# A change to a kernel

A Trainium2 kernel in raw Bass. Each change is traced through the code before it is run; then its result is given, and at the end why.

## The inputs

The reference program's inputs, by name, type and shape:

~~~text
x: float32 [3125, 128]
src: int32 [100000]
dst: int32 [100000]
edge_type_200: int32 [100000]
L0_gnn_rel_embed: float32 [200, 128]
L0_gnn_W_r1: float32 [128, 128]
L0_gnn_W_sl1: float32 [128, 128]
L0_gnn_W_el1: float32 [128, 128]
L0_gnn_W_r2: float32 [128, 128]
L0_gnn_W_sl2: float32 [128, 128]
L0_gnn_W_el2: float32 [128, 128]
L1_gnn_Wqk: float32 [128, 128]
L1_gnn_bqk: float32 [128]
L1_gnn_Wv: float32 [128, 128]
L1_gnn_bv: float32 [128]
L1_gnn_Wo: float32 [128, 128]
L1_gnn_bo: float32 [128]
L1_gnn_gamma: float32 [128]
L1_gnn_beta: float32 [128]
~~~

## The kernel

This version passes the check below. Parts that the changes do not touch are left out, as marked.

~~~python
from contextlib import ExitStack
import numpy as np
import concourse.bass as bass
from concourse import mybir
F32 = mybir.dt.float32
F16 = mybir.dt.float16
BF16 = mybir.dt.bfloat16
I32 = mybir.dt.int32
ALU = mybir.AluOpType
ACT = mybir.ActivationFunctionType
AX = mybir.AxisListType
N = 3125
E = 100000
D = 128
RELS = 200
NP = 125
NB = N // NP
TILES = E // NP
RH = 2
RL = RELS // RH
PL = NB + RH
EPS = 1e-5
SLOPE = (1.0 / 8.0 + 1.0 / 3.0) / 2.0
ROUND = 1.5 * 2.0**23
ROWS = 100
GT = 4
RT = TILES // ROWS
GROUPS = TILES // GT
PAD = 19
NS = N + PAD
LO = 126
LINES = ((0, 0), (15, -493), (32, -449), (50, -365))
BATCHES = (tuple((4, w) for w in (2, 3, 3, 3, 4, 4, 4, 5, 5, 5, 5, 6, 6, 6, 7, 7, 7, 7, 8, 8))
           + tuple((3, w) for w in (8, 9, 9, 9, 9, 10, 10, 10, 10, 11, 11, 11, 11, 11, 12, 12, 12, 12, 13, 13,
                                    14, 14, 14, 14, 14, 14, 15, 15, 15, 16, 16, 16, 16, 16, 16, 17, 17, 17, 17, 17)))
LONG = 20
WM = BATCHES[-1][1]
ONE_BANK = 95
SPANS = (18, 36)
def first_group(b):
    return sum(n for n, _ in BATCHES[:b])
def width(g):
    b = 0
    while first_group(b + 1) <= g:
        b += 1
    return BATCHES[b][1]
def start(g, t):
    a, b = LINES[t]
    return max(0, round((2 * a * g + b) / 1024)) if t else 0
def reach(g):
    w = width(g)
    assert all(start(g, t + 1) <= start(g, t) + w for t in range(GT - 1))
    return start(g, GT - 1) + w
assert all(reach(g) <= SPANS[g >= ONE_BANK] for g in range(GROUPS))
def view(base, at, rows, cols, dt):
    size = {F32: 4, I32: 4, F16: 2, BF16: 2}[dt]
    v = base[0:rows, at // 4:(at + cols * size) // 4]
    return v if dt == F32 else v.bitcast(dt)
def one_hot_bytes(b):
    n, w = BATCHES[b]
    return n * GT * (2 * LO + (NB * w + w % 2) + RH * w) * 2
HALF = tuple(max(one_hot_bytes(b) for b in range(len(BATCHES)) if b % 2 == 0 and (b < LONG) == early) for early in (True, False))
RING = max(b % 2 * HALF[b >= LONG] + one_hot_bytes(b) for b in range(len(BATCHES)))
def ring(work, b):
    n, w = BATCHES[b]
    tiles = n * GT
    at = b % 2 * HALF[b >= LONG]
    lo = view(work, at, NP, tiles * 2 * LO + 2, F16)
    at += tiles * 2 * LO * 2
    mw = NB * w + w % 2
    m = view(work, at, NP, tiles * mw, F16).rearrange("p (t c) -> p t c", t=tiles)
    at += tiles * mw * 2
    r = view(work, at, NP, tiles * RH * w, F16).rearrange("p (t c) -> p t c", t=tiles)
    return lo, m, r
def planes_of(g):
    return ((0, 0, PL),) if g < ONE_BANK else ((0, 0, 14), (1, 14, PL))
def within(nc, v, most):
    return nc.s_assert_within(v, 0, most, skip_runtime_bounds_check_because="the fields are clamped before they are packed")
LB = 2
CHUNKS = -(-NB // LB)
READY = (58, 82, 100, 115, 128, 140, 151, 162, 171, 180, 189, 197, 200)
FIRST_SLOT = 66
KEY_AT, X_AT, PART_AT, HEAD = 2112, 2500, 2760, 500
KEY_TILES = 48
MOVED = 44
KEY_GROUP, PART_GROUP, HEAD_CHUNK = 156, 165, 6
DIRECT = 10
def blocks_of(c):
    return min(LB, NB - c * LB)
def batch_of(g):
    b = 0
    while first_group(b + 1) <= g:
        b += 1
    return b
def plan():
    slots = [[] for _ in range(GROUPS + 1)]
    for c in range(CHUNKS):
        s0 = FIRST_SLOT if c == 0 else READY[c] + 3
        s1 = READY[c + 1] + 1 if c + 1 < CHUNKS else GROUPS
        s0, s1 = min(s0, GROUPS), min(s1, GROUPS)
        slots[s0].append(("own", c, 0))
        for j in range(NB):
            slots[s0 + 1 + (s1 - s0) * j // (NB + 1) if s0 < GROUPS else GROUPS].append(("sum", c, j))
        slots[s1].append(("self", c, 0))
        slots[s1].append(("rest", c, 0))
        slots[min(GROUPS, s1 + 2)].append(("agg", c, 0))
    at = {}
    for g, steps in enumerate(slots):
        for kind, c, j in steps:
            at[kind, c] = g
    assert all(at["agg", c] <= at["own", c + 1] for c in range(CHUNKS - 1))
    return slots, at
PARTS_B = NB * 3 * D * 2
HN_B = NB * D * 4
WORK = 41840 + 512
ORDER2 = tuple(range(2, CHUNKS - 1)) + (1, 0, CHUNKS - 1)
MOST_STEP = 25
def places_of_layers(work):
    found = {}
    at = 0
    def place(name, rows, cols, dt=F32, begin=None):
        nonlocal at
        at = at if begin is None else begin
        found[name] = view(work, at, rows, cols, dt)
        at += cols * {F32: 4, I32: 4, F16: 2, BF16: 2}[dt]
        at += -at % 4
        assert at <= WORK, name
    place("rel_parts", RL, RH * 3 * D, BF16, RING)
    place("wr", D, D)
    place("ws", D, 2 * D)
    place("ht", D, LB * NP)
    place("t1", NP, LB * D)
    place("t2", NP, LB * D)
    place("iota_h", NP, NB * WM + WM % 2, F16)
    place("carry", 128, 2 * 28, F16)
    place("places", 1, GROUPS, I32)
    place("ones_h", RL, 2, F16)
    place("degs", NP, NB)
    place("half", NP, 1)
    place("hn", 128, NB * D, F32, 0)
    place("parts", NP, NB * 3 * D, BF16)
    place("h_t2", D, LB * NP)
# ... lines 143 to 164 left out
def messages(nc, ctx, T, src, dst, rel, x, rel_embed, weights1, weights2, wqk_d, bqk_d, h_dram, h1_dram, heads, x2, h3):
    flat, counts, work, ident_h, small = T["counts_flat"], T["counts"], T["work"], T["ident_h"], T["small"]
    flat_b = flat[:, :].bitcast(BF16).rearrange("p (h d) -> p h d", d=NS)
    flat_f = flat[:, :].bitcast(F32).rearrange("p (h d) -> p h d", d=NS // 2)
    def sem(name):
        return ctx.enter_context(nc.semaphore(name))
    local = ExitStack()
    psum = local.enter_context(nc.psum_tensor("sums", [128, 8, 512], F32))
    key_ps = psum.rearrange("p (k b) c -> p k (b c)", b=2)
    P = places_of_layers(work)
# ... lines 175 to 179 left out
    def place(plane, at, rows, cols, dt):
        cells = cols * {F32: 2, I32: 2, F16: 1}[dt]
        v = flat[0:rows, plane * NS + at:plane * NS + at + cells]
        return v if dt == F16 else v.bitcast(dt)
    EDGES = E // ROWS
    dst_i, src_i, rel_i = (place(5 + a, 100, ROWS, EDGES, I32) for a in range(3))
# ... lines 186 to 194 left out
    def tiny(cols, dt=F32):
        nonlocal small_at
        small_at += 2 * cols
        return place(16, small_at - 2 * cols, ROWS, cols, dt)
    base, tb, nx, starts = (tiny(RT) for _ in range(4))
    group_i = tiny(RT, I32)
    gb, after, room, limit, least, w_c = (tiny(2) for _ in range(6))
# ... lines 202 to 211 left out
    def parts1(c):
        at = PART_AT if c < HEAD_CHUNK else 0
        return flat_b[0:NP, 0:NB, at:at + 3 * D].rearrange("p j (s f) -> p j s f", s=3)
    def key_plane(b):
        return b // 3 if b < LONG else 7 + (b - LONG) // 4
    def keys_of(b):
        t = BATCHES[b][0] * GT
        if b < MOVED:
            piece = counts[0:NP, key_plane(b), KEY_AT:KEY_AT + 8 * KEY_TILES].rearrange("p (a t k) -> p a t k", a=2, k=4)
            i = (b % 3 if b < LONG else (b - LONG) % 4) * t
            return piece[:, 0, i:i + t, :], piece[:, 1, i:i + t, :]
        piece = counts[0:NP, b - MOVED, 3 * D:3 * D + 8 * t].rearrange("p (a t k) -> p a t k", a=2, k=4)
        return piece[:, 0], piece[:, 1]
    KEY_PIECES = ((0, 1, 48, 0), (1, 5, 48, 48), (6, 1, 32, 288), (7, 10, 48, 320))
    def key_copy(k, piece):
        p0, n, t, t0 = KEY_PIECES[piece]
        out = counts[0:NP, p0:p0 + n, KEY_AT:KEY_AT + 8 * KEY_TILES].rearrange("p n (a t k) -> p n a t k", a=2, k=4)
        out = out[:, :, k % 2, 0:t, k // 2 * 2:k // 2 * 2 + 2]
        got = key_ps[0:NP, k, t0:t0 + n * t].rearrange("p (n t) -> p n t", n=n)[:, :, :, None].broadcast_to([NP, n, t, 2])
        return out, got
# ... lines 232 to 243 left out
    own_done, ht_out, self_done, self_taken, sums_done, agg_out, agg_done = (
        sem("m_" + n) for n in ("own_done", "ht_out", "self_done", "self_taken", "sums_done", "agg_out", "agg_done"))
    iso_set, norm_set, y_step, y_done, h1_out = (sem("m_" + n) for n in ("iso_set", "norm_set", "y_step", "y_done", "h1_out"))
    put_out, parts_moved, keys_moved, heads_in = (sem(n) for n in ("put_out", "parts_moved", "keys_moved", "heads_in"))
    hn_in = [sem(f"hn_in{i}") for i in range(4)]
    rounded2, parts2_ready = sem("rounded2"), sem("parts2_ready")
    slots, at_slot = plan()
    PIECES2 = ((0, 5), (5, 10), (10, 15), (15, 20), (20, 22), (22, 24), (24, 25))
    assert PIECES2[3][1] == DIRECT * LB
    piece_of = lambda j: next(i for i, (j0, j1) in enumerate(PIECES2) if j < j1)
    SCALED = 34
    ROUNDS = ((40, 45, 50, 55, 60), (48, 53, 58, 63, 68))
    RESTS = ((12, 13, 14, 16, 17), (14, 15, 16, 18, 19))
    R = {n: sem("r_" + n) for n in ("begin", "edges", "ramp", "prep", "hot", "used", "block_sum", "block_out", "again", "deg", "deg_step",
                                    "root", "hn_in", "rounded", "parts", "turned", "turned_out", "summed", "summed_out", "self", "el", "agg",
                                    "step", "chunk", "rounded2", "parts2")}
    r_at = HN_B
    def r_place(rows, cols, dt):
        nonlocal r_at
        v = view(work, r_at, rows, cols, dt)
        r_at += cols * 4
        assert r_at <= PARTS_B + HN_B
        return v
# ... lines 267 to 276 left out
    PLANES = ((0, NB, node, NP), (NB, PL, kind, RL))
    FULL = NB // LB
    r_chunks = lambda eng, f: (f(0, LB), eng_loop(eng, f), f(FULL, NB - FULL * LB))
    def eng_loop(eng, f):
        with eng.Fori(1, FULL) as c:
            f(c, LB)
    def again_sp(sp):
        sp.wait_ge(R["begin"], 1)
        with nc.allow_non_contiguous_dma("the second path loads the edges one by one"):
            for t, v in ((node_i, src), (dest_i, dst), (type_i, rel)):
                sp.dma_start(t, v.rearrange("(t p) -> p t", p=NP)).then_inc(R["edges"], 16)
        sp.dma_start(hn[0:NP, :], h_dram).then_inc(R["hn_in"], 16)
    def again_pool(pool):
        pool.wait_ge(R["begin"], 1)
        pool.iota(ramp_i, pattern=[[1, NP]], base=0, channel_multiplier=0).then_inc(R["ramp"], 1)
    def again_pe(pe):
# ... lines 293 to 308 left out
        def chunk(c, nb):
# ... lines 310 to 331 left out
            for b in range(nb):
                last = pe.matmul(r_agg[:, b, :], r_aggt[:, b * NP:(b + 1) * NP], wr, start=True, stop=True)
            last.then_inc(R["agg"], 1)
        r_chunks(pe, chunk)
        pe.wait_ge(R["parts2"], 10)
# ... lines 337 to 345 left out
        def chunk(c, nb):
            act.wait_ge(R["turned"], c + 1)
            act.copy(r_ht[:, 0:nb * NP], r_h[:, 0:nb * NP]).then_inc(R["turned_out"], 1)
            act.wait_ge(R["summed"], c + 1)
            act.copy(r_aggt[:, 0:nb * NP], r_g[:, 0:nb * NP]).then_inc(R["summed_out"], 1)
            act.wait_ge(R["self"], c + 1)
            for b in range(nb):
                act.mul(t1[:, b, :], r_self[:, b, 1, :], iso[:, bass.ds(c * LB + b, 1)]).then_inc(R["el"], 1)
# ... lines 354 to 360 left out
    def again_dve(dve):
# ... lines 362 to 392 left out
        def split(rounded, ready):
            for i in range(5):
                v = slice(5 * i, 5 * i + 5)
                dve.wait_ge(R[rounded], 2 * i + 1)
                dve.tensor_tensor(hn_n[:, v, :], hn_n[:, v, :], parts[:, v, 0, :], ALU.subtract).then_inc(R[ready], 1)
                dve.wait_ge(R[rounded], 2 * i + 2)
                dve.tensor_tensor(parts[:, v, 2, :], hn_n[:, v, :], parts[:, v, 1, :], ALU.subtract).then_inc(R[ready], 1)
        split("rounded", "parts")
        def chunk(c, nb):
            per = 2 * LB
            dve.wait_ge(R["el"], c * LB + nb)
            for b in range(nb):
                dve.scalar_tensor_tensor(t1[:, b, :], r_self[:, b, 0, :], some[:, bass.ds(c * LB + b, 1)], t1[:, b, :], ALU.mult, ALU.add).then_inc(R["step"], 1)
            dve.wait_ge(R["agg"], c + 1)
            dve.wait_ge(R["step"], c * per + nb)
            for b in range(nb):
                dve.scalar_tensor_tensor(t1[:, b, :], r_agg[:, b, :], norm[:, bass.ds(c * LB + b, 1)], t1[:, b, :], ALU.mult, ALU.add).then_inc(R["step"], 1)
            dve.wait_ge(R["step"], c * per + 2 * nb)
            t = t1[:, 0:nb, :]
            dve.scalar_tensor_tensor(hn_n[:, bass.ds(c * LB, nb), :], t, SLOPE, t, ALU.mult, ALU.max).then_inc(R["chunk"], 1)
# ... lines 413 to 421 left out
    L = {n: sem("l2_" + n) for n in ("wts", "ident", "turned", "turned_out", "summed", "summed_out", "self", "el", "agg", "step", "chunk", "x_in",
                                     "last_in", "x2_ready", "x2_out", "x2_last", "h3_ready", "h3_out", "h3_last", "var", "root", "h3_turned",
                                     "h3_t_out", "qk", "power")}
    LAST = CHUNKS - 1
    cells = lambda c: slice(c * LB * NP, c * LB * NP + blocks_of(c) * NP)
    x_of = lambda i: x_last if i == LAST else xc
    by_block = lambda v, c: v[cells(c), :].rearrange("(b p) f -> p b f", p=NP)
    with nc.Block() as block:
        @block.sync
        def _(sp):
# ... lines 432 to 446 left out
            def store(c):
                sp.wait_ge(y_done, c + 1)
                sp.dma_start(h1_dram[:, c * LB * D:(c + 1) * LB * D], t1.rearrange("p b f -> p (b f)")).then_inc(h1_out, 16)
            store(0)
# ... lines 451 to 463 left out
            for i in range(5):
                v = slice(5 * i, 5 * i + 5)
                sp.dma_start(counts[0:NP, v, 0:3 * D], counts[0:NP, v, PART_AT:PART_AT + 3 * D]).then_inc(parts_moved, 16)
            for c in range(3, DIRECT):
                store(c)
            sp.wait_ge(ring_free, len(BATCHES))
            sp.wait_ge(h1_out, 16 * DIRECT)
            for i, (j0, j1) in enumerate(PIECES2[:4]):
                sp.dma_start(hn[0:NP, j0 * D:j1 * D], h1_dram[:, j0 * D:j1 * D]).then_inc(hn_in[i], 16)
# ... lines 473 to 481 left out
            with sp.If_ne(flag, 0):
                sp.wait_ge(heads_in, 16 * 5)
                again_sp(sp)
                sp.wait_ge(R["parts2"], 10)
            sp.wait_ge(put, 2 * GROUPS)
            sp.wait_ge(agg_done, CHUNKS)
            for t, v in zip((wr, ws[:, 0:D], ws[:, D:]), weights2):
# ... lines 489 to 491 left out
            sp.dma_start(x_last, by_block(x, LAST)).then_inc(L["last_in"], 16)
            sp.wait_ge(y_done, CHUNKS)
            for i, c in enumerate(ORDER2[:-1]):
                if i:
# ... lines 496 to 511 left out
        def _(pool):
            steps = [0]
            def link(ins):
                steps[0] += 1
                ins.then_inc(pool_step, 1)
                pool.wait_ge(pool_step, steps[0])
            def by_group(tile, values):
                link(pool.memset(tile, values[-1][1]))
                for (_, v), (g, _) in reversed(list(zip(values, values[1:]))):
                    link(pool.affine_select(out=tile, in_=tile, compare_op=ALU.is_ge, fill=float(v), base=-g,
                                            pattern=[[1, 2]], channel_multiplier=2))
# ... lines 523 to 559 left out
            with pool.If_ne(flag, 0):
                again_pool(pool)
                pool.wait_ge(R["parts2"], 10)
            pool.wait_ge(put, 2 * GROUPS)
            pool.wait_ge(norm_set, CHUNKS)
            pool.memset(ident, 0.0).then_inc(L["ident"], 1)
# ... lines 566 to 575 left out
        def _(dve):
            steps = [0]
            def link(ins):
                steps[0] += 1
                ins.then_inc(prep, 1)
                dve.wait_ge(prep, steps[0])
# ... lines 582 to 585 left out
            dve.wait_ge(tables_done, 1)
            link(dve.tensor_tensor(gb, by_tile(base)[:, :, 0], limit, ALU.min))
            link(dve.tensor_tensor(by_tile(tb), by_tile(starts), over(gb), ALU.add))
            dve.wait_ge(next_in, 16)
            link(dve.tensor_copy(after[:, 0:1], gb[:, 1:2]))
            link(dve.tensor_copy(after[:, 1:2], nxt_i))
            link(dve.tensor_tensor(after, after, gb, ALU.subtract))
            link(dve.tensor_tensor(after, after, room, ALU.min))
            link(dve.tensor_scalar(after, after, 0.0, None, ALU.max))
            dve.scalar_tensor_tensor(words, after, 4096.0, gb, ALU.mult, ALU.add).then_inc(words_done, 1)
# ... lines 596 to 616 left out
                link(dve.tensor_scalar(bad[:, 1:2], dst_i[:, EDGES - 1:], nx[:, RT - 1:], None, ALU.is_gt))
                at = 2 + 2 * RT
                every = lambda v: v.rearrange("p (c e) -> p c e", e=MOST_STEP)[:, :, 0]
                link(dve.memset(bad[:, at:at + 1], 0.0))
                dve.wait_ge(dst_2_in, 16)
                link(dve.tensor_tensor(same, every(dst_i[0:ROWS - 2, :]), every(dst_2), ALU.is_equal))
                link(dve.tensor_reduce(bad[0:ROWS - 2, at:at + 1], same, AX.X, ALU.max))
                link(dve.tensor_tensor(nx, nx, tb, ALU.subtract))
                link(dve.tensor_tensor(by_tile(bad[:, 2:2 + RT]), by_tile(nx), over(w_c), ALU.is_ge))
                link(dve.tensor_tensor(bad[:, 2 + RT:2 + 2 * RT], base, tb, ALU.is_lt))
                link(dve.tensor_tensor(bad[:, at + 1:at + 3], by_tile(base)[:, :, 0], limit, ALU.is_gt))
                dve.wait_ge(outside_set, 3)
                link(dve.tensor_tensor(bad[:, at + 3:at + 5], by_tile(base)[:, :, 0], least, ALU.is_lt))
                link(dve.memset(bad[:, at + 5:], 0.0))
                link(dve.tensor_scalar(bad[0:1, at + 5:], base[0:1, 0:1], 0.0, None, ALU.is_gt))
                dve.tensor_reduce(T["outside"][0:ROWS, :], bad, AX.X, ALU.max).then_inc(outside_ready, 1)
            for k in (0, 2):
                dve.wait_ge(keys_turned, k + 1)
                dve.tensor_copy(*key_copy(k, 0)).then_inc(first_keys, 1)
            def statistics():
                dve.wait_ge(x_in, 16 * 5)
                for j in range(NB):
                    last = dve.bn_stats(stat[:, j, :], xs[:, j, :])
                link(last)
                dve.tensor_copy(mark, stat[0:1, 0, 0:1])
                for j in range(NB):
                    dve.bn_aggr(mv[:, j, :], stat[:, j, :]).then_inc(stats_done, 1)
            def relations():
                dve.wait_ge(rel_in, 16)
                for s in range(3):
                    dve.tensor_copy(rel_parts[:, :, s, :], rel_f).then_inc(rel_step, 1)
                    dve.wait_ge(rel_step, 2 * s + 1)
                    dve.tensor_tensor(rel_f, rel_f, rel_parts[:, :, s, :], ALU.subtract).then_inc(rel_step, 1)
                    dve.wait_ge(rel_step, 2 * s + 2)
            parts_t = parts1(0)
            def ending(c):
                nb = blocks_of(c)
                dve.wait_ge(agg_done, c + 1)
                dve.wait_ge(norm_set, c + 1)
                agg = psum[0:NP, 7, 0:LB * D].rearrange("p (b f) -> p b f", f=D)
                for b in range(nb):
                    k = c * LB + b
                    dve.scalar_tensor_tensor(t1[:, b, :], agg[:, b, :], norm[:, k:k + 1], t1[:, b, :], ALU.mult, ALU.add).then_inc(y_step, 1)
                done = LB * c + nb + c
                dve.wait_ge(y_step, done)
                t = t1[:, 0:nb, :]
                dve.tensor_tensor(t, t, t2[:, 0:nb, :], ALU.add).then_inc(y_step, 1)
                dve.wait_ge(y_step, done + 1)
                out = t if c < DIRECT else hn_n[:, c * LB:c * LB + nb, :]
                dve.scalar_tensor_tensor(out, t, SLOPE, t, ALU.mult, ALU.max).then_inc(y_done, 1)
            def position(g):
                b = batch_of(g)
                return 3 * (b + 1) + (g - first_group(b)) * 3 // BATCHES[b][0] + 1
            endings = {}
            for c in range(CHUNKS):
                if at_slot["agg", c] < GROUPS:
                    endings.setdefault(position(at_slot["agg", c]), []).append(c)
            for b, (n, w) in enumerate(BATCHES):
                if b == 0:
                    dve.wait_ge(first_keys, 4)
                if b == 3:
                    dve.wait_ge(later_keys, 12)
                if b == MOVED:
                    dve.wait_ge(keys_moved, 16 * 8)
                if b > 1:
                    dve.wait_ge(ring_free, b - 1)
                    dve.wait_ge(ring_ready, b - 1)
                lo, m, r = ring(work, b)
                t = n * GT
                key_lo, key_mr = keys_of(b)
                dve.tensor_tensor(lo[:, 0:t * 2 * LO].rearrange("p (t c two) -> p t c two", c=LO // 2, two=2),
                                  iota_h[:, None, 0:LO].rearrange("p o (c two) -> p o c two", two=2).broadcast_to([NP, 2 * t, LO // 2, 2]),
                                  key_lo.rearrange("p t (k two) -> p (t k) two", two=2)[:, :, None, :].broadcast_to([NP, 2 * t, LO // 2, 2]), ALU.is_equal)
                for c in endings.get(3 * b, ()):
                    ending(c)
                for k, out, c in ((0, m, NB * w + w % 2), (1, r, RH * w)):
                    last = dve.tensor_tensor(out.rearrange("p t (c two) -> p t c two", two=2),
                                             iota_h[:, None, 0:c].rearrange("p o (c two) -> p o c two", two=2).broadcast_to([NP, t, c // 2, 2]),
                                             key_mr[:, :, None, 2 * k:2 * k + 2].broadcast_to([NP, t, c // 2, 2]), ALU.is_equal)
                    if k == 0:
                        for q in endings.get(3 * b + 1, ()):
                            ending(q)
                last.then_inc(ring_ready, 1)
                for q in endings.get(3 * b + 2, ()):
                    ending(q)
                if b == 0:
                    checks()
                if b == 1:
                    statistics()
                if b == 3:
                    relations()
                if b == 6:
                    dve.wait_ge(root_x, 1)
                    dve.scalar_tensor_tensor(shift_x, mv[:, :, 0], -1.0, rstd, ALU.mult, ALU.mult).then_inc(scales_done, 1)
                    dve.wait_ge(outside_sum, 1)
                    dve.tensor_scalar(T["flag"][:, :], psum[0:1, 7, 0:1], 0.0, None, ALU.is_gt).then_inc(flagged, 1)
                for i in range(5):
                    v = slice(5 * i, 5 * i + 5)
                    if b == RESTS[0][i]:
                        dve.wait_ge(rounded1[0], i + 1)
                        dve.wait_ge(h_out[i], 16)
                        dve.tensor_tensor(xs[:, v, :], xs[:, v, :], parts_t[:, v, 0, :], ALU.subtract).then_inc(rest1[0], 1)
                    if b == RESTS[1][i]:
                        dve.wait_ge(rounded1[1], i + 1)
                        dve.tensor_tensor(parts_t[:, v, 2, :], xs[:, v, :], parts_t[:, v, 1, :], ALU.subtract).then_inc(rest1[1], 1)
            for p in sorted(endings):
                if p >= 3 * len(BATCHES):
                    for c in endings[p]:
                        ending(c)
            def split(i):
                v = slice(*PIECES2[i])
                dve.wait_ge(rounded2, 2 * i + 1)
                dve.tensor_tensor(hn_n[:, v, :], hn_n[:, v, :], parts[:, v, 0, :], ALU.subtract).then_inc(parts2_ready, 1)
                dve.wait_ge(rounded2, 2 * i + 2)
                dve.tensor_tensor(parts[:, v, 2, :], hn_n[:, v, :], parts[:, v, 1, :], ALU.subtract).then_inc(parts2_ready, 1)
            ending(DIRECT)
            for i in range(4):
                split(i)
            split(4)
            ending(DIRECT + 1)
            split(5)
            ending(DIRECT + 2)
            split(6)
            flag = dve.alloc_register("again_dve")
            dve.wait_ge(flagged, 1)
            dve.reg_load(flag, T["flag"][0:1, 0:1])
            with dve.If_ne(flag, 0):
                again_dve(dve)
            done = [0]
            def counted(ins):
                done[0] += 1
                ins.then_inc(L["step"], 1)
            def all_done():
                dve.wait_ge(L["step"], done[0])
            for i, c in enumerate(ORDER2):
                nb = blocks_of(c)
                first = c * LB
                xv = x_of(i)[:, 0:nb, :]
                t = tmp[:, 0:nb, :]
                dve.wait_ge(L["el"], sum(blocks_of(q) for q in ORDER2[:i + 1]))
                for b in range(nb):
                    counted(dve.scalar_tensor_tensor(tmp[:, b, :], self_v[:, b, 0, :], some[:, first + b:first + b + 1], tmp[:, b, :], ALU.mult, ALU.add))
                dve.wait_ge(L["agg"], i + 1)
                all_done()
                for b in range(nb):
                    counted(dve.scalar_tensor_tensor(tmp[:, b, :], agg_v[:, b, :], norm[:, first + b:first + b + 1], tmp[:, b, :], ALU.mult, ALU.add))
                all_done()
                counted(dve.scalar_tensor_tensor(t, t, SLOPE, t, ALU.mult, ALU.max))
                all_done()
                if i == LAST:
                    dve.wait_ge(L["last_in"], 16)
                else:
                    dve.wait_ge(L["x_in"], 16 * (i + 1))
                dve.tensor_tensor(t, t, xv, ALU.add).then_inc(L["x2_ready"], 1)
                dve.wait_ge(L["x2_ready"], i + 1)
# ... lines 772 to 788 left out
        def _(pe):
# ... lines 790 to 802 left out
            def layer1(kind, c, j):
# ... lines 804 to 807 left out
                if kind == "own":
                    pe.wait_ge(put, 2 * READY[c])
                    if c:
                        pe.wait_ge(agg_out, c)
                    else:
                        pe.wait_ge(outside_set, 3)
                        pe.wait_ge(flagged, 1)
# ... lines 815 to 825 left out
                    last.then_inc(own_done, 1)
                if kind == "sum":
                    if j == 0:
                        pe.wait_ge(ht_out, c + 1)
# ... lines 830 to 833 left out
                if kind == "self":
                    if c == 0:
                        pe.wait_ge(wts1, 16 * 3)
                    else:
                        pe.wait_ge(y_done, c)
                    for b in range(nb):
                        last = pe.matmul(ps2[0:NP, b * 2 * D:(b + 1) * 2 * D], ht[:, b * NP:(b + 1) * NP], ws, start=True, stop=True)
                    last.then_inc(self_done, 1)
                if kind == "rest":
# ... lines 843 to 847 left out
                    last.then_inc(sums_done, 1)
                if kind == "agg":
                    pe.wait_ge(agg_out, c + 1)
                    pe.wait_ge(self_taken, c + 1)
# ... lines 852 to 854 left out
            for b, (n, w) in enumerate(BATCHES):
                lo, m, r = ring(work, b)
                pe.wait_ge(ring_ready, b + 1)
                for q in range(n):
                    g = first_group(b) + q
                    if g < 3:
                        pe.wait_ge(later_keys, 3 * (g + 1))
                    else:
                        pe.wait_ge(put, 2 * (g - 2))
                    span = SPANS[g >= ONE_BANK]
                    wins = [(psum[:, 2 * (g % 3) + i, 0:(h1 - h0) * span].rearrange("p (h d) -> p h d", d=span), h0, h1) for i, h0, h1 in planes_of(g)]
                    for t in range(GT):
                        k = q * GT + t
                        cols = slice(start(g, t), start(g, t) + w)
                        for win, h0, h1 in wins:
                            c = min(h1, NB) - h0
                            pe.matmul(win[:, 0:c, cols], lo[:, k * 2 * LO:k * 2 * LO + 128],
                                      m[:, k, h0 * w:(h0 + c) * w].rearrange("p (h d) -> p h d", d=w), start=t == 0, stop=False, skip_group_check=True)
                        last = pe.matmul(win[:, c:, cols], lo[:, (2 * k + 1) * LO:(2 * k + 1) * LO + 128],
                                         r[:, k, :].rearrange("p (h d) -> p h d", d=w), start=False, stop=False, skip_group_check=True)
                    if q == n - 1:
                        last.then_inc(ring_free, 1)
                    for step in slots[g]:
                        layer1(*step)
                    pe.wait_ge(carry_ready, g + 1)
# ... lines 880 to 882 left out
                    if g == 12:
                        pe.wait_ge(later_keys, 12)
                        pe.wait_ge(outside_ready, 1)
                        pe.matmul(psum[0:1, 7, 0:1], T["outside"][:, :], one, start=True, stop=True).then_inc(outside_sum, 1)
                    if g == FIRST_SLOT:
                        flag = pe.alloc_register("again_pe")
                        pe.reg_load(flag, T["flag"][0:1, 0:1])
            for step in slots[GROUPS]:
                layer1(*step)
            with pe.If_ne(flag, 0):
                again_pe(pe)
            def own(i, c):
                for b in range(blocks_of(c)):
                    k = c * LB + b
                    if i == 0:
                        pe.wait_ge(parts2_ready, 2 * piece_of(k) + 2)
                    for s in range(3):
                        last = pe.matmul(ps_h[:, b * NP:(b + 1) * NP], parts[:, k, s, :], ident_h[0:NP, 0:NP], start=s == 0, stop=s == 2)
                last.then_inc(L["turned"], 1)
            def sums(i, c):
                w = blocks_of(c) * NP
                for j in range(NB):
                    if i == 0 and j in (j0 for j0, _ in PIECES2):
                        pe.wait_ge(parts2_ready, 2 * piece_of(j) + 2)
                    for s in range(3):
                        pe.matmul(ps_g[:, 0:w], parts[:, j, s, :], counts[0:NP, j, cells(c)], start=j == 0 and s == 0, stop=False)
                for h in range(RH):
                    for s in range(3):
                        last = pe.matmul(ps_g[:, 0:w], rel_parts[:, h, s, :], counts[0:RL, NB + h, cells(c)], start=False, stop=h == RH - 1 and s == 2)
                last.then_inc(L["summed"], 1)
            def h3_turn(i, c):
                pe.wait_ge(L["h3_ready"], i + 1)
                for b in range(blocks_of(c)):
                    last = pe.transpose(ps_x[:, b * NP:(b + 1) * NP], x_of(i)[:, b, :], ident[0:NP, 0:NP])
                last.then_inc(L["h3_turned"], 1)
            def weigh(i, c):
# ... lines 919 to 927 left out
                for b in range(blocks_of(c)):
                    last = pe.matmul(agg_v[:, b, :], agg_t2[:, b * NP:(b + 1) * NP], wr, start=True, stop=True)
                last.then_inc(L["agg"], 1)
            def qk(i, c):
                w = blocks_of(c) * NP
                pe.wait_ge(L["h3_t_out"], i + 1)
                pe.matmul(ps_q[:, 0:w], wqk, h3_t[:, 0:w], start=True, stop=True).then_inc(L["qk"], 1)
            pe.wait_ge(put, 2 * GROUPS)
            for i, c in enumerate(ORDER2):
                if c == 1:
# ... lines 938 to 950 left out
        def _(act):
# ... lines 952 to 961 left out
            def layer1(kind, c):
# ... lines 963 to 976 left out
                if kind == "self":
                    act.wait_ge(self_done, c + 1)
                    act.wait_ge(iso_set, 2 * c + 2)
                    if c:
                        act.wait_ge(y_done, c)
                        act.wait_ge(h1_out, 16 * min(c, DIRECT))
                    for b in range(nb):
                        k = c * LB + b
# ... lines 985 to 992 left out
            def round1(i, s):
                v = slice(5 * i, 5 * i + 5)
                if s == 0:
                    act.wait_ge(normed, 5 * (i + 1))
                else:
                    act.wait_ge(rest1[0], i + 1)
                act.copy(parts_t[:, v, s, :], xs[:, v, :]).then_inc(rounded1[s], 1)
            act.wait_ge(words_in, 16)
            CHUNK = 20
            for g in range(GROUPS):
                if g % CHUNK == 0:
                    regs = [act.alloc_register(f"place{g + k}") for k in range(CHUNK)]
# ... lines 1005 to 1016 left out
                act.wait_ge(summed, g + 1)
                if g + 1 < GROUPS:
                    slot = carry[:, (g + 1) % 2, :]
                    if g < ONE_BANK:
                        act.copy(slot[:, 0:PL, None], buf[:, 0, 0:PL * span].rearrange("p (h d) -> p h d", d=span)[:, :, bass.ds(step, 1)]).then_inc(carry_ready, 1)
                    else:
                        act.copy(slot.rearrange("p (b h) -> p b h", b=2)[:, :, :, None],
                                 buf[:, :, 0:14 * span].rearrange("p b (h d) -> p b h d", d=span)[:, :, :, bass.ds(step, 1)]).then_inc(carry_ready, 1)
# ... lines 1025 to 1027 left out
                for i, h0, h1 in planes_of(g):
                    act.copy(counts[:, h0:h1, bass.ds(at0, c)], buf[:, i, 0:(h1 - h0) * span].rearrange("p (h d) -> p h d", d=span)[:, :, 0:c]
                             ).then_inc(put, 2 if g < ONE_BANK else 1)
                if SCALED <= g < SCALED + NB:
                    j = g - SCALED
# ... lines 1033 to 1035 left out
                for s in range(2):
                    if g in ROUNDS[s]:
                        round1(ROUNDS[s].index(g), s)
                for kind, q, _ in slots[g]:
                    if kind in ("own", "self", "rest"):
                        layer1(kind, q)
            def split(i):
                v = slice(*PIECES2[i])
                if i < 4:
                    act.wait_ge(hn_in[i], 16)
                else:
                    act.wait_ge(y_done, DIRECT + i - 3)
                act.copy(parts[:, v, 0, :], hn_n[:, v, :]).then_inc(rounded2, 1)
                act.wait_ge(parts2_ready, 2 * i + 1)
                act.copy(parts[:, v, 1, :], hn_n[:, v, :]).then_inc(rounded2, 1)
            for kind, q, _ in slots[GROUPS]:
                if kind in ("own", "self", "rest"):
                    layer1(kind, q)
                    if kind == "own" and q == DIRECT + 1:
                        for i in range(5):
                            split(i)
                    if kind == "rest" and q == DIRECT + 2:
                        split(5)
            split(6)
# ... lines 1060 to 1064 left out
            def late(i, c):
                w = blocks_of(c) * NP
                act.wait_ge(L["h3_turned"], i + 1)
                act.copy(h3_t[:, 0:w], ps_x[:, 0:w]).then_inc(L["h3_t_out"], 1)
            def rows(i, c):
                w = blocks_of(c) * NP
                act.wait_ge(L["qk"], i + 1)
                act.activation(qk_t[:, cells(c)], ps_q[:, 0:w], ACT.Identity, bias=bqk)
# ... lines 1073 to 1093 left out
AB = 4
CLIP = 5.0
def attention(nc, ctx, T, wv, bv, wo, bo, gamma, beta, x2, out):
    counts, flat, work, small, ident = T["counts"], T["counts_flat"], T["work"], T["small"], T["ident"]
    def sem(name):
        return ctx.enter_context(nc.semaphore("a_" + name))
    at = 0
    spare_at = NB * NS
    def place(rows, cols):
        nonlocal at
        v = view(work, at, rows, cols, F32)
        at += cols * 4
        assert at <= WORK
        return v
    def spare(rows, cols):
        nonlocal spare_at
        v = flat[0:rows, spare_at:spare_at + 2 * cols].bitcast(F32)
        spare_at += 2 * cols
        assert spare_at <= PL * NS
        return v
    WIDE = AB * NP
# ... lines 1115 to 1117 left out
    PB = 4
# ... lines 1119 to 1135 left out
    def ps(name):
        return local.enter_context(nc.psum_tensor("a_" + name, [128, 512], F32))
# ... lines 1138 to 1146 left out
    FULL = NB // AB
    assert NB - FULL * AB == 1
    units = [(c, j, 1) for c in range(FULL) for j in range(NB)] + [(FULL, j, min(AB, NB - j)) for j in range(0, NB, AB)]
    first_unit = lambda c: c * NB
    end_unit = lambda c: (c + 1) * NB if c < FULL else len(units)
    blocks = lambda c: AB if c < FULL else 1
    halves = lambda c: ((0, 2), (1, 2)) if c < FULL else ((0, 1),)
    cols = lambda u: units[u][2] * NP if units[u][0] == FULL else WIDE
    AHEAD = 3
    N_AT, F_AT, BEGIN_AT, END_AT = 3, 4, 6, (7, 16)
    LAST_N, LAST_F, LAST_BEGIN = 0, 1, 2
    def bc(v):
        return v.rearrange("(o f) -> o f", o=1).broadcast_to([NP, D])
    def rows(v, c, h, n):
        at = c * WIDE + 2 * h * NP
        return v[at:at + n * NP, :].rearrange("(b p) f -> p b f", p=NP)
    with nc.Block() as block:
# ... lines 1164 to 1178 left out
        def _(pe):
            def score(u):
                c, j, n = units[u]
                out = ps_s[u % 4]
                if c < FULL:
                    last = pe.matmul(out[0:NP, :WIDE], qk_t[:, j * NP:(j + 1) * NP], qk_t[:, c * WIDE:(c + 1) * WIDE], start=True, stop=True)
                else:
                    for i in range(n):
                        last = pe.matmul(out[0:NP, i * NP:(i + 1) * NP], qk_t[:, (j + i) * NP:(j + i + 1) * NP], qk_t[:, FULL * WIDE:], start=True, stop=True)
                last.then_inc(scores, 1)
            def weighted(u):
                c, j, n = units[u]
                pe.wait_ge(p_ready, u + 1)
                if j == 0 and c > 1:
                    pe.wait_ge(hv_out, c - 1)
                for i in range(n):
                    last = pe.matmul(ps_o[c % 2][:, 0:cols(u) // n], h3[:, j + i, :], pbuf[u % PB][:, i * NP:i * NP + cols(u) // n],
                                     start=j + i == 0, stop=j + i == NB - 1)
                last.then_inc(pv_done, 1)
            def totals(c):
                pe.wait_ge(acc_done, end_unit(c))
                if c:
                    pe.wait_ge(inv_step, 2 * c - 1)
                if c < FULL:
                    for b in range(AB):
                        last = pe.matmul(ps_n[0:NP, b:b + 1], acc[c % 2][:, b * NP:(b + 1) * NP], ones, start=True, stop=True)
                else:
                    for b in range(AB):
                        last = pe.matmul(ps_n[0:NP, 0:1], acc[c % 2][:, b * NP:(b + 1) * NP], ones, start=b == 0, stop=b == AB - 1)
                last.then_inc(n_done, 1)
            def final(c):
                pe.wait_ge(hv_out, c + 1)
                if c:
                    for h, _ in halves(c - 1):
                        pe.wait_ge(y_ready[h], c)
                for b in range(blocks(c)):
                    last = pe.matmul(ps_f[0:NP, b * D:(b + 1) * D], hv[:, b * NP:(b + 1) * NP], wvo, start=True, stop=True)
                last.then_inc(f_done, 1)
# ... lines 1217 to 1251 left out
            def root(c, h, n):
                pool.wait_ge(var_done[h], c + 1)
                pool.tensor_tensor(rstd[h][:, 0:n], mv[h][:, 0:n, 1], power.broadcast_to([NP, n]), ALU.pow).then_inc(root_done[h], 1)
# ... lines 1255 to 1277 left out
            def below(u):
                act.wait_ge(scores, u + 1)
                s = ps_s[u % 4][0:NP, 0:cols(u)]
                act.activation(s, s, ACT.Relu, bias=five, scale=-float(D) ** -0.5).then_inc(limited, 1)
            def exponent(u):
                act.wait_ge(limited, u + 1)
                s = ps_s[u % 4][0:NP, 0:cols(u)]
                act.activation(s, s, ACT.Exp, bias=five, scale=-1.0).then_inc(exped, 1)
            def take(c):
                act.wait_ge(pv_done, end_unit(c))
                if c:
                    act.wait_ge(f_done, c)
                w = blocks(c) * NP
                act.copy(hv[:, 0:w], ps_o[c % 2][:, 0:w]).then_inc(hv_out, 1)
# ... lines 1292 to 1308 left out
        def _(dve):
            done = [0]
            def counted(ins):
                done[0] += 1
                ins.then_inc(step, 1)
            def all_done():
                dve.wait_ge(step, done[0])
# ... lines 1316 to 1328 left out
            def begin(c):
                nb = blocks(c)
                dve.wait_ge(n_done, c + 1)
                dve.tensor_scalar(inv[:, 0:nb], ps_n[0:NP, 0:nb], 1e-30, None, ALU.max).then_inc(inv_step, 1)
                dve.wait_ge(inv_step, 2 * c + 1)
                dve.reciprocal(inv[:, 0:nb], inv[:, 0:nb]).then_inc(inv_step, 1)
                dve.wait_ge(inv_step, 2 * c + 2)
                dve.wait_ge(f_done, c + 1)
            def ending(c, h, n, part):
                at = c * AB + 2 * h
                v = y[h][:, 0:n, :]
                if part == 0:
                    if c:
                        dve.wait_ge(y_out[h], 16 * c)
                    for b in range(n):
                        k = 2 * h + b
                        counted(dve.scalar_tensor_tensor(y[h][:, b, :], ps_f[0:NP, k * D:(k + 1) * D], inv[:, k:k + 1], h3[:, at + b, :], ALU.mult, ALU.add))
                if part == 1:
                    all_done()
                    for b in range(n):
                        counted(dve.scalar_tensor_tensor(y[h][:, b, :], bvo, some[:, at + b:at + b + 1], y[h][:, b, :], ALU.mult, ALU.add))
                if part == 2:
                    all_done()
                    counted(dve.tensor_tensor(v, v, bo_b[:, None, :].broadcast_to([NP, n, D]), ALU.add))
                if part == 3:
                    all_done()
                    for b in range(n):
                        counted(dve.bn_stats(bn[h][:, b, :], y[h][:, b, :]))
                if part == 4:
                    all_done()
                    dve.tensor_copy(mark, bn[h][0:1, 0, 0:1])
                    for b in range(n):
                        counted(dve.bn_aggr(mv[h][:, b, :], bn[h][:, b, :]))
                    all_done()
                    dve.tensor_scalar(mv[h][:, 0:n, 1], mv[h][:, 0:n, 1], EPS, None, ALU.add).then_inc(var_done[h], 1)
                if part == 5:
                    dve.wait_ge(root_done[h], c + 1)
                    for b in range(n):
                        counted(dve.tensor_scalar(y[h][:, b, :], y[h][:, b, :], mv[h][:, b, 0:1], rstd[h][:, b:b + 1], ALU.subtract, ALU.mult))
                if part == 6:
                    all_done()
                    counted(dve.tensor_tensor(v, v, gamma_b[:, None, :].broadcast_to([NP, n, D]), ALU.mult))
                if part == 7:
                    all_done()
                    counted(dve.tensor_tensor(v, v, beta_b[:, None, :].broadcast_to([NP, n, D]), ALU.add))
                if part == 8:
                    all_done()
                    dve.wait_ge(xr_in[h], 16 * (c + 1))
                    dve.tensor_tensor(v, v, xr[h][:, 0:n, :], ALU.add).then_inc(y_ready[h], 1)
# ... lines 1378 to 1410 left out
def program(nc, x, src, dst, rel, rel_embed, w_r1, w_sl1, w_el1, w_r2, w_sl2, w_el2, wqk, bqk, wv, bv, wo, bo, gamma, beta, out):
    h_dram = nc.dram_tensor("h_nodes", (NP, NB * D), F32).ap()
    h1_dram = nc.dram_tensor("h_layer_one", (NP, NB * D), F32).ap()
    heads = nc.dram_tensor("first_columns", (NP, NB * HEAD), F16).ap()
    x2 = nc.dram_tensor("x_after_messages", (N, D), F32).ap()
    h3 = nc.dram_tensor("h_attention", (NP, NB * D), F32).ap()
    with ExitStack() as ctx:
        def sb(name, shape, dt):
            return ctx.enter_context(nc.sbuf_tensor(name, shape, dt))
        flat = sb("counts", [128, PL * NS], F16)
        T = {"counts_flat": flat, "counts": flat[:, :].rearrange("p (h d) -> p h d", d=NS),
             "work": sb("work", [128, WORK // 4], F32),
# ... lines 1423 to 1427 left out
        T["h3_in"] = [ctx.enter_context(nc.semaphore(f"h3_in{i}")) for i in range(6)]
        messages(nc, ctx, T, src, dst, rel, x, rel_embed, (w_r1, w_sl1, w_el1), (w_r2, w_sl2, w_el2), wqk, bqk, h_dram, h1_dram, heads, x2, h3)
        attention(nc, ctx, T, wv, bv, wo, bo, gamma, beta, x2, out)
_INS = ["x", "src", "dst", "edge_type_200", "L0_gnn_rel_embed", "L0_gnn_W_r1", "L0_gnn_W_sl1", "L0_gnn_W_el1", "L0_gnn_W_r2", "L0_gnn_W_sl2",
        "L0_gnn_W_el2", "L1_gnn_Wqk", "L1_gnn_bqk", "L1_gnn_Wv", "L1_gnn_bv", "L1_gnn_Wo", "L1_gnn_bo", "L1_gnn_gamma", "L1_gnn_beta"]
def kernel(**inputs):
# ... lines 1434 to 1437 left out
    for name in _INS:
        a = np.ascontiguousarray(inputs[name])
        arrays[f"in_{name}"] = a
        args.append(nc.dram_tensor(f"in_{name}", a.shape, mybir.dt.from_np(a.dtype), kind="ExternalInput").ap())
    args.append(nc.dram_tensor("out_0", (N, D), F32, kind="ExternalOutput").ap())
# ... lines 1443 to 1446 left out
~~~

## The check

Each version is built for the chip and then run in the instruction-level simulator with its race detector on. The run must end, and the outputs must be finite and agree with the reference within bounds. A version can fail by a data race, a semaphore race, a deadlock, NaN or inf, wrong values, a read of memory that it has not written, or a refusal by the build. The simulator fills memory that was never written with NaN and refuses most reads of bytes that still belong to an earlier tile.

## Change 1, to the kernel above

~~~diff
--- before.py
+++ after.py
@@ -79,7 +79,8 @@
 LB = 2
 CHUNKS = -(-NB // LB)
 READY = (58, 82, 100, 115, 128, 140, 151, 162, 171, 180, 189, 197, 200)
-FIRST_SLOT = 66
+FIRST_SLOT = 72
+AT_ONCE = 8
 KEY_AT, X_AT, PART_AT, HEAD = 2112, 2500, 2760, 500
 KEY_TILES = 48
 MOVED = 44
@@ -100,7 +101,8 @@
         s0, s1 = min(s0, GROUPS), min(s1, GROUPS)
         slots[s0].append(("own", c, 0))
         for j in range(NB):
-            slots[s0 + 1 + (s1 - s0) * j // (NB + 1) if s0 < GROUPS else GROUPS].append(("sum", c, j))
+            slots[min(s0 + 1 + j // AT_ONCE, GROUPS)].append(("sum", c, j))
+        s1 = min(s0 + 1 + NB // AT_ONCE, GROUPS)
         slots[s1].append(("self", c, 0))
         slots[s1].append(("rest", c, 0))
         slots[min(GROUPS, s1 + 2)].append(("agg", c, 0))
@@ -653,6 +655,8 @@
                 nb = blocks_of(c)
                 dve.wait_ge(agg_done, c + 1)
                 dve.wait_ge(norm_set, c + 1)
+                if c:
+                    dve.wait_ge(y_done, c)
                 agg = psum[0:NP, 7, 0:LB * D].rearrange("p (b f) -> p b f", f=D)
                 for b in range(nb):
                     k = c * LB + b
~~~

### Trace

1. Hunks in order.
- `FIRST_SLOT` 66 → 72 moves chunk 0's `own` and PE's flag load; `AT_ONCE = 8` is new.
- `plan()`: sums go eight per slot, and `s1` becomes `min(s0 + 1 + NB // AT_ONCE, GROUPS)`. This moves `self`, `rest`, `agg`, `at_slot` and so `endings`.
- `ending(c)`: DVE gains `dve.wait_ge(y_done, c)` for c > 0.

2. Slots by hand (GROUPS = 200, NB = 25, 25 // 8 = 3).
- c=0: own 72, sums 73..76, self/rest 76, agg 78.
- c=1: own 85, s1 89, agg 91.
- c=6: own 154, s1 158, agg 160.
- c=9: own 183, s1 187, agg 189.
- c=10: own 192, s1 196, agg 198.
- c=11 and 12: own clamps to 200, and everything lands at 200.
The assertion `at["agg", c] <= at["own", c + 1]` holds: 78 ≤ 85, 189 ≤ 192, 198 ≤ 200. Sum 24 shares the slot of `self` but is appended earlier, so list order stays sum, self, rest.

3. Do chunk 0's compressed sums outrun the split of h? j=20 now sits in slot 75, in batch 18 (groups 72..75). The last split is at `RESTS[1][4]` = 19, after DVE builds batch 19. That build waits `ring_free` ≥ 18, met by batches 0..17, and `rounded1[1]` ≥ 5 comes from ACT at group 68. Neither needs PE past slot 75. PE's own wait on this split is in left-out `layer1` lines; if it is there, no cycle forms.

4. Does the new DVE wait block? `ending(c)` calls are in order on DVE and each ends `.then_inc(y_done, 1)`. At the first `ending(1)` the count becomes 1 through the earlier call alone. No other engine has to act, so it is reachable.

5. Can `self` of a middle chunk deadlock against its preceding ending? PE at slot 196 (batch 58, groups 194..196) waits `y_done` ≥ 10. `ending(9)` has agg at 189, batch 56 (188..190): position 3·57 + 1 + 1 = 173, in batch 57 after its `ring_ready`. DVE there needs only `ring_free` ≥ 56, met by batches 0..55, and PE's agg at 189. There is no cycle.

6. Which chunks enter `endings`? The test is `if at_slot["agg", c] < GROUPS`. Formerly c=10 had s1 = READY[11] + 1 = 198 and agg min(200, 200) = 200, so it stayed out. Now its agg is 198 and it enters: batch 59 holds 197..199, position 3·60 + 1·3//3 + 1 = 182. The loop `if p >= 3 * len(BATCHES)` (180) therefore emits `ending(10)`. Straight after it, the unchanged line `ending(DIRECT)` emits `ending(10)` again.

7. First `ending(10)`: `y_step` enters at 30 (three per two-block chunk). Two products bring 32, `done` = 20 + 2 + 10 = 32, the add brings 33, and `y_done` becomes 11. Its last operation reads `t1` and writes `hn_n`.

8. Second `ending(10)`: `agg_done` ≥ 11, `norm_set` ≥ 11 and `y_done` ≥ 10 are all already true. The new wait asks for 10, not 11, so it does not order this call after the first call's last read of `t1`. The two products write `t1` again. Then `dve.wait_ge(y_step, 32)` passes at once because the count is at least 33, and the add reads `t1` with no effective wait on those products. `done + 1` = 33 is stale too. The Trainium skill's VectorE page says the pipeline DRAIN does not make a same-engine read-after-write safe, so queue order does not close this.

9. Does another engine touch `t1` then? ACT's `self` for c=11 waits `y_done` ≥ 11, given by the first call, and `h1_out` ≥ 160. Its writes are in left-out lines. Independently, ACT's `split(4)` waits `y_done` ≥ DIRECT + 1 = 11 and reads `hn_n[:, 20:22]`, which the second call rewrites. Nothing orders those two accesses.

10. Later effects: `y_done` is one ahead, so `split(5)`'s wait for 12 can pass before chunk 11's ending. `ending(11)` waits `y_step` 35, a value the repeated call itself reaches. Values would be wrong too: the repeat adds the aggregate and `t2` to `t1` again. All `>=` waits still become true, so no hang follows.

11. Ranking: the duplicated ending is certain from the static plan. Its unordered accesses to `t1` and `hn_n` come before any output comparison, so a data race is forecast ahead of wrong values.

Verdict before the run: it fails with a data race (chance of passing: 4 in 100).

### Result

The version failed with a data race.

~~~text
RaceCondition: Single-core race (core 0)
WRITE(work) without proper synchronization with prior op READ(work) which is DVE instruction #331, but this WRITE is only synchronized with DVE instructions through #330.
Prior Instruction I-1076 : DVE TensorScalarPtr wait:S[m_y_step]>=33 out=[dt.float32@work_set+2560:[[10588, 125], [1, 256]]] in=[dt.float32@work_set+9562:[[10588, 125], [1, 256]], 0.22916666666666666, dt.float32@work_set+9562:[[10588, 125], [1, 256]]] op0=AluOpType.mult reverse0=False op1=AluOpType.max reverse1=False apply_transpose=False is_tensor_scalar_addr=False is_scalar_tensor_tensor=True is_tensor_tensor_scan=False negate_second_output=False  update:S[m_y_done]++1
Current Instruction I-1080 : DVE TensorScalarPtr wait:S[m_y_done]>=10 out=[dt.float32@work_set+9562:[[10588, 125], [1, 128]]] in=[dt.float32@sums_set+3584:[[4096, 125], [1, 128]], dt.float32@small_set+20:[[75, 125], [1, 1]], dt.float32@work_set+9562:[[10588, 125], [1, 128]]] op0=AluOpType.mult reverse0=False op1=AluOpType.add reverse1=False apply_transpose=False is_tensor_scalar_addr=False is_scalar_tensor_tensor=True is_tensor_tensor_scan=False negate_second_output=False  update:S[m_y_step]++1
~~~

## Trying a fix

Steps 6 and 8 found this: I-1076 (`m_y_step` >= 33) ends the first `ending(10)` and reads `t1` at 9562; I-1080, waiting only for `m_y_done` >= 10, begins the second and overwrites it. A repair must emit `ending(DIRECT)` once, whichever slot its agg gets.

~~~diff
--- before.py
+++ after.py
@@ -734,5 +734,6 @@
                 dve.wait_ge(rounded2, 2 * i + 2)
                 dve.tensor_tensor(parts[:, v, 2, :], hn_n[:, v, :], parts[:, v, 1, :], ALU.subtract).then_inc(parts2_ready, 1)
-            ending(DIRECT)
+            if at_slot["agg", DIRECT] >= GROUPS:
+                ending(DIRECT)
             for i in range(4):
                 split(i)
~~~

The guard is the complement of the test that fills `endings`, so chunk 10 ends once, at position 182; chunks 11 and 12 stay at slot 200 and were never doubled. The `y_step` and `y_done` counts are exact again. The early `hn_n` write covers bytes 10240 to 11263, in the even half of the ring, which batch 58 left before slot 198, while batch 59 starts at 17088. The remaining risk is a later fault in left-out lines that this race hid. Chance of passing: 88 in 100.

The patched version passed the check.

The run confirms that emitting `ending(DIRECT)` once removes the race and that none it hid remains in the simulator; the patched version was not run on a chip. The patch cures the fault: the guard and the test that fills `endings` are complements, so chunk 10 ends once under either plan. It adds no wait and gives up nothing of the change. Chunks 11 and 12 stay at slot 200, so their explicit calls need no guard.

## Why change 1 failed

The rule that decides the case comes from the message: a write must be synchronized with the earlier read of the same bytes, and between two compute instructions on DVE order in the engine's queue does not count for the checker. Before the change chunk 10 had its agg at 200, outside `endings`, so only the explicit call emitted it.

A chip would likely be harmed as well (not run): the repeat applies the aggregate and `t2` to a used `t1` and rewrites `hn_n`. The reported write-after-read pair alone is not shown harmful there.

The trace in hindsight. The forecast was right. Step 6 decided it, and steps 7 and 8 gave the pair and the wait values of the message.

Step 5 is false in "DVE there needs only `ring_free` ≥ 56": `ending(9)` also waits `norm_set` >= 10, whose setter is not printed, so its "no cycle" was not fully closed. The passing run settles that doubt for the simulator.

Step 3 leaned on left-out `layer1` lines for PE's wait, and step 9 on left-out ACT writes; the patched version keeps the same slots.

Step 9 is also false in "Nothing orders those two accesses". Before `split(4)`, ACT runs `split(0)` to `split(3)`, each of which waits `parts2_ready` >= 2 * i + 1. DVE raises that semaphore in its own splits, which stand after the repeated ending in its queue, so ACT's read of `hn_n[:, 20:22]` comes after the rewrite.

The further faults in step 10, the early `split(5)` and the wrong values, come from the duplicate, so the patched version does not have them.

To carry over. When a change to a static schedule moves work across a threshold such as `GROUPS`, recompute which items fall on each side and check that code emitted by hand for the old boundary case is not emitted a second time.
